# Attention-phase reschedule: residual half of the transposed activations moved from VectorE to GpSimd, and per-step order rearranged on ACT, DVE and PE

A Trainium2 kernel in raw Bass, reviewed for correctness before it was run.

## The reference

~~~python
import numpy as np
import jax
import jax.numpy as jnp
def _softmax(x, axis=-1):
    return jax.nn.softmax(x, axis=axis)
def _gelu(x):
    return jax.nn.gelu(x, approximate=True)
def _silu(x):
    return jax.nn.silu(x)
def _sigmoid(x):
    return jax.nn.sigmoid(x)
def _layernorm(x, axis=-1, eps=1e-05):
    m = jnp.mean(x, axis=axis, keepdims=True)
    v = jnp.var(x, axis=axis, keepdims=True)
    return (x - m) / jnp.sqrt(v + eps)
def _scatter_add(tgt, idx, src, axis=0):
    return tgt.at[idx].add(src)
def _segment_sum(src, seg, n):
    return jax.ops.segment_sum(src, seg, n)
kernel_name = 'mk_seq_preln_d1_jaxref_r8_cb44a8'
def setup_inputs(seed: int=0):
    np.random.seed(seed)
    _w = jnp.asarray
    def _L0_attn_setup():
        import jax, jax.numpy as jnp
        import numpy as np
        FEATS = 128
        HEAD = 16
        HEAD_DIM = FEATS // HEAD
        EPS = 1e-12
        def _l2norm(t):
            n = jnp.sqrt(jnp.sum(t * t, axis=-1, keepdims=True))
            return t / jnp.maximum(n, EPS)
        key = jax.random.key(seed)
        ks = jax.random.split(key, 10)
        s = 0.02
        inp = {'x': jax.random.normal(ks[0], (4, 256, FEATS), dtype=jnp.float32), 'Wq': jax.random.normal(ks[1], (FEATS, FEATS), dtype=jnp.float32) * s, 'bq': jnp.zeros((FEATS,), dtype=jnp.float32), 'Wk': jax.random.normal(ks[2], (FEATS, FEATS), dtype=jnp.float32) * s, 'bk': jnp.zeros((FEATS,), dtype=jnp.float32), 'Wv': jax.random.normal(ks[3], (FEATS, FEATS), dtype=jnp.float32) * s, 'bv': jnp.zeros((FEATS,), dtype=jnp.float32), 'Wo': jax.random.normal(ks[4], (FEATS, FEATS), dtype=jnp.float32) * s, 'bo': jnp.zeros((FEATS,), dtype=jnp.float32), 'm': jnp.full((HEAD,), 0.5, dtype=jnp.float32)}
        return inp
    _L0_attn_in = _L0_attn_setup()
    def _L0_ffn_setup():
        import jax, jax.numpy as jnp
        import numpy as np
        B, S, H = (2, 256, 128)
        N, F, SF, K = (16, 128, 512, 1)
        key = jax.random.key(seed)
        ks = jax.random.split(key, 7)
        std = 0.02
        return {'hidden_states': jax.random.normal(ks[0], (B, S, H), dtype=jnp.float32), 'router_w': jax.random.normal(ks[1], (N, H), dtype=jnp.float32) * std, 'gate_up_proj': jax.random.normal(ks[2], (N, H, 2 * F), dtype=jnp.float32) * std, 'down_proj': jax.random.normal(ks[3], (N, F, H), dtype=jnp.float32) * std, 'shared_gate_w': jax.random.normal(ks[4], (SF, H), dtype=jnp.float32) * std, 'shared_up_w': jax.random.normal(ks[5], (SF, H), dtype=jnp.float32) * std, 'shared_down_w': jax.random.normal(ks[6], (H, SF), dtype=jnp.float32) * std}
    _L0_ffn_in = _L0_ffn_setup()
    _d = {'L0_attn_x': _L0_attn_in['x'], 'L0_attn_Wq': _L0_attn_in['Wq'], 'L0_attn_bq': _L0_attn_in['bq'], 'L0_attn_Wk': _L0_attn_in['Wk'], 'L0_attn_bk': _L0_attn_in['bk'], 'L0_attn_Wv': _L0_attn_in['Wv'], 'L0_attn_bv': _L0_attn_in['bv'], 'L0_attn_Wo': _L0_attn_in['Wo'], 'L0_attn_bo': _L0_attn_in['bo'], 'L0_attn_m': _L0_attn_in['m'], 'L0_ffn_router_w': _L0_ffn_in['router_w'], 'L0_ffn_gate_up_proj': _L0_ffn_in['gate_up_proj'], 'L0_ffn_down_proj': _L0_ffn_in['down_proj'], 'L0_ffn_shared_gate_w': _L0_ffn_in['shared_gate_w'], 'L0_ffn_shared_up_w': _L0_ffn_in['shared_up_w'], 'L0_ffn_shared_down_w': _L0_ffn_in['shared_down_w']}
    _x0 = _d['L0_attn_x']
    _d['L0_attn_x'] = jax.random.normal(jax.random.fold_in(jax.random.key(seed), 1), (4, 1024, 128), dtype=_x0.dtype)
    del _x0
    return _d
def reference(L0_attn_x, L0_attn_Wq, L0_attn_bq, L0_attn_Wk, L0_attn_bk, L0_attn_Wv, L0_attn_bv, L0_attn_Wo, L0_attn_bo, L0_attn_m, L0_ffn_router_w, L0_ffn_gate_up_proj, L0_ffn_down_proj, L0_ffn_shared_gate_w, L0_ffn_shared_up_w, L0_ffn_shared_down_w):
    def _L0_attn_ref(x, Wq, bq, Wk, bk, Wv, bv, Wo, bo, m):
        import jax, jax.numpy as jnp
        import numpy as np
        FEATS = 128
        HEAD = 16
        HEAD_DIM = FEATS // HEAD
        EPS = 1e-12
        def _l2norm(t):
            n = jnp.sqrt(jnp.sum(t * t, axis=-1, keepdims=True))
            return t / jnp.maximum(n, EPS)
        b, n, f = x.shape
        def proj(W, bias):
            y = x @ W + bias
            return y.reshape(b, n, HEAD, HEAD_DIM).transpose(0, 2, 1, 3)
        q = _l2norm(proj(Wq, bq))
        k = _l2norm(proj(Wk, bk))
        v = proj(Wv, bv)
        sim = jnp.einsum('bhid,bhjd->bhij', q, k)
        sigma_m = jax.nn.sigmoid(m).reshape(1, HEAD, 1, 1)
        scaling = jnp.asarray(n, dtype=x.dtype) ** sigma_m
        attn = sim / scaling
        out = jnp.einsum('bhij,bhjd->bhid', attn, v)
        out = out.transpose(0, 2, 1, 3).reshape(b, n, f)
        return out @ Wo + bo
    def _L0_ffn_ref(hidden_states, router_w, gate_up_proj, down_proj, shared_gate_w, shared_up_w, shared_down_w):
        import jax, jax.numpy as jnp
        import numpy as np
        B, S, H = (2, 256, 128)
        N, F, SF, K = (16, 128, 512, 1)
        b, s, h = hidden_states.shape
        hidden = hidden_states.reshape(-1, h)
        t = hidden.shape[0]
        logits = hidden @ router_w.T
        top_vals, top_idx = jax.lax.top_k(logits, K)
        scores = jnp.full_like(logits, -jnp.inf)
        scores = scores.at[jnp.arange(t)[:, None], top_idx].set(top_vals)
        scores = jax.nn.sigmoid(scores.astype(jnp.float32)).astype(hidden.dtype)
        routed_in = hidden[None, :, :] * scores.T[:, :, None]
        gate_up = jnp.einsum('nth,nhf->ntf', routed_in, gate_up_proj)
        gate, up = jnp.split(gate_up, 2, axis=-1)
        routed_out = jnp.einsum('ntf,nfh->nth', up * jax.nn.silu(gate), down_proj)
        expert_sum = routed_out.sum(axis=0)
        shared = jax.nn.silu(hidden @ shared_gate_w.T) * (hidden @ shared_up_w.T) @ shared_down_w.T
        return (shared + expert_sum).reshape(b, s, h)
    x = L0_attn_x
    x = x + _L0_attn_ref(_layernorm(x, axis=-1), L0_attn_Wq, L0_attn_bq, L0_attn_Wk, L0_attn_bk, L0_attn_Wv, L0_attn_bv, L0_attn_Wo, L0_attn_bo, L0_attn_m)
    x = x + _L0_ffn_ref(_layernorm(x, axis=-1), L0_ffn_router_w, L0_ffn_gate_up_proj, L0_ffn_down_proj, L0_ffn_shared_gate_w, L0_ffn_shared_up_w, L0_ffn_shared_down_w)
    return x
_drawn_inputs = setup_inputs
def setup_inputs(seed=0):
    import zlib
    import numpy as np
    out = dict(_drawn_inputs(seed))
    spreads = {'L0_attn_bq': (0.0, 0.392),
     'L0_attn_bk': (0.0, 0.1),
     'L0_attn_bv': (0.0, 0.1),
     'L0_attn_bo': (0.0, 0.1),
     'L0_attn_m': (0.5, 0.6)}
    factors = {'L0_ffn_router_w': 8.0,
     'L0_ffn_gate_up_proj': 8.0,
     'L0_ffn_down_proj': 8.0,
     'L0_ffn_shared_gate_w': 4.85,
     'L0_ffn_shared_up_w': 4.812,
     'L0_ffn_shared_down_w': 4.825}
    for name, (base, spread) in spreads.items():
        noise = np.random.default_rng([zlib.crc32(name.encode()), seed]).standard_normal(out[name].shape)
        drawn = base * np.exp(spread * noise) if base else spread * noise
        out[name] = jnp.asarray(drawn.astype(out[name].dtype))
    for name, factor in factors.items():
        out[name] = (out[name] * factor).astype(out[name].dtype)
    return out
~~~

## The kernel before

This version passed the check below.

Parts that the change does not touch are left out, as marked.

~~~python
from contextlib import ExitStack
import numpy as np
import concourse.bass as bass
from concourse import mybir
ALU = mybir.AluOpType
ACT = mybir.ActivationFunctionType
AX = mybir.AxisListType
F32 = mybir.dt.float32
F32R = mybir.dt.float32r
I32 = mybir.dt.int32
P = 128
def build_block(nc, x, Wq, bq, Wk, bk, Wv, bv, Wo, bo, m, router_w, gate_up, down, shared_gate, shared_up,
                shared_down, out):
    B, S, D = x.shape
    HEADS = m.shape[0]
    HD = D // HEADS
    E, _, F2 = gate_up.shape
    F = F2 // 2
    SF = shared_gate.shape[0]
    T = B * S
    NT = T // P
    TB = S // P
    Q = 4
    NQ = NT // Q
    QB = TB // Q
    KC = SF // P
    NG = -(-(NT + E - 1) // Q)
    SLOT_TILES = NG * Q
    SLOTS = SLOT_TILES * P
    QKV = 3 * D
    QRING = 2
    RING = 3
    EPS = 1e-5
    EC = 4
    C1 = 4
    assert D == P and F == P and QB == 2 and NG == 12 and KC == 4
    x_slots = nc.dram_tensor("x_slots", (SLOTS, D), F32, kind="Internal").ap()
    y_slots = nc.dram_tensor("y_slots", (SLOTS, D), F32, kind="Internal").ap()
    x_rows = x.rearrange("b (j p) d -> p (b j) d", p=P)
    out_rows = out.rearrange("b (j p) d -> p (b j) d", p=P)
    with ExitStack() as ctx:
        def sb(name, shape, dt=F32):
            return ctx.enter_context(nc.sbuf_tensor(name, shape, dt))
        def sem(name):
            return ctx.enter_context(nc.semaphore(name))
        xres = sb("xres", [P, NT, D])
        xn = sb("xn", [P, NT, D])
        hT = sb("hT", [P, 2, T], F32R)
        st1 = sb("st1", [P, NT, 6])
        mv1 = sb("mv1", [P, NT, 2])
        rs1 = sb("rs1", [P, NT])
        nm2 = sb("nm2", [P, NT])
        st2 = sb("st2", [P, NT, 6])
        mv2 = sb("mv2", [P, NT, 2])
        rs2 = sb("rs2", [P, NT])
        w_o = sb("w_o", [P, D])
        ident = sb("ident", [P, P])
# ... lines 58 to 64 left out
        sdT = sb("sdT", [P, 2, KC * D], F32R)
        w_gu = sb("w_gu", [P, 2, E, F2], F32R)
        w_dn = sb("w_dn", [P, E, D])
        top = sb("top", [P, NT])
        score = sb("score", [P, NT])
        cnt = sb("cnt", [P, E])
        tot_i = sb("tot_i", [P, E], I32)
        til_i = sb("til_i", [P, E], I32)
        til = sb("til", [P, E])
        til_end = sb("til_end", [P, E])
        base = sb("base", [P, E])
        pos_f = sb("pos_f", [P, NT])
        pos = sb("pos", [P, NT], I32)
        eid_f = sb("eid_f", [1, SLOT_TILES])
        eid = sb("eid", [1, SLOT_TILES], I32)
        rank_key = sb("rank_key", [P, NT, E])
        run_mask = sb("run_mask", [P, E, NT])
        tile_no = sb("tile_no", [1, SLOT_TILES, E])
        with ExitStack() as attention:
            def sb_a(name, shape, dt=F32):
                return attention.enter_context(nc.sbuf_tensor(name, shape, dt))
            w_raw = sb_a("w_raw", [P, 2, EC, F2])
            qkv = sb_a("qkv", [P, QRING, Q, QKV])
            sq = sb_a("sq", [P, Q, 2 * D])
            xT = sb_a("xT", [P, 2, Q * P])
            qT = sb_a("qT", [P, RING, Q * P])
            ss = sb_a("ss", [P, 2, Q, 2 * HEADS])
            rn = sb_a("rn", [P, 2, Q, 2 * HEADS])
            vkm = sb_a("vkm", [P, 2, D])
            wb = sb_a("wb", [P, 2, D])
            w_qkv = sb_a("w_qkv", [P, QKV])
            b_qkv = sb_a("b_qkv", [P, QKV])
            center = sb_a("center", [P, P])
            w_c = sb_a("w_c", [P, QKV])
            b_o = sb_a("b_o", [P, D])
            m_col = sb_a("m_col", [P, 1])
            m_tmp = sb_a("m_tmp", [P, 4])
            head_mask = sb_a("head_mask", [P, D])
            rw_in = sb_a("rw_in", [E, D])
            sg_in = sb_a("sg_in", [P, KC, D])
            su_in = sb_a("su_in", [P, KC, D])
            sd_in = sb_a("sd_in", [P, SF])
        sg_act = sb("sg_act", [P, 2, 512])
        s_act = sb("s_act", [P, 2, 512])
        s_spl = sb("s_spl", [P, 2, 2, 512], F32R)
        yT = sb("yT", [P, 512])
        xgT = sb("xgT", [P, 2, 2, Q * P], F32R)
        e_actT = sb("e_actT", [P, 2, Q * P])
        xg = sb("xg", [P, 2, Q, D])
        eg_act = sb("eg_act", [P, 2, Q, F])
        e_act = sb("e_act", [P, 2, Q, F])
# ... lines 116 to 121 left out
        bank = [ctx.enter_context(nc.psum_tensor(f"bank{i}", [P, 512], F32)) for i in range(4)]
        pair = ctx.enter_context(nc.psum_tensor("quad_banks", [P, 4, 512], F32))
        ps_xT, ps_qy, ps_vk, ps_log = bank
        ps_yT, ps_y = bank[0], bank[1]
        ps_gT, ps_aT, ps_yg = bank[0], bank[1], bank[2]
        setup_bank = bank[3]
        ld_x = [sem(f"ld_x{c}") for c in range(NQ)]
        ld_we = [sem(f"ld_we{n}") for n in range(E // EC)]
        ld_wd, ld_m = sem("ld_wd"), sem("ld_m")
        ld_wa, ld_ws = sem("ld_wa"), sem("ld_ws")
        we_hi, we_lo = sem("we_hi"), sem("we_lo")
        k_col, k_id, k_pool = sem("k_col"), sem("k_id"), sem("k_pool")
        z_done, zero_st = sem("z_done"), sem("zero_st")
        dch = sem("dch")
        ach = sem("ach")
        m_step = sem("m_step")
        var1, std1, rstd1 = sem("var1"), sem("std1"), sem("rstd1")
        center_rdy, wc_mm, wc_rdy, bo_add = sem("center_rdy"), sem("wc_mm"), sem("wc_rdy"), sem("bo_add")
        xT_mm, xT_sb = sem("xT_mm"), sem("xT_sb")
        qkv_mm, qkv_sb, sq_done, ss_done = sem("qkv_mm"), sem("qkv_sb"), sem("sq_done"), sem("ss_done")
        ssum, nrm, rn_rdy = sem("ssum"), sem("nrm"), sem("rn_rdy")
        v_rdy, q_rdy = sem("v_rdy"), sem("q_rdy")
        vk_mm, vkm_rdy, wb_mm, wb_rdy = sem("vk_mm"), sem("vkm_rdy"), sem("wb_mm"), sem("wb_rdy")
        qT_mm, qT_sb, y_mm, x1_rdy = sem("qT_mm"), sem("qT_sb"), sem("y_mm"), sem("x1_rdy")
        var2, std2, rstd2, h_rdy = sem("var2"), sem("std2"), sem("rstd2"), sem("h_rdy")
        su_mm, su_cp, su_lo, log_mm = sem("su_mm"), sem("su_cp"), sem("su_lo"), sem("log_mm")
        hT_rdy = sem("hT_rdy")
        top_rdy, score_rdy, hs_rdy, cnt_rdy, cnt_mm, pos_rdy, eid_rdy = (
            sem("top_rdy"), sem("score_rdy"), sem("hs_rdy"), sem("cnt_rdy"), sem("cnt_mm"), sem("pos_rdy"),
            sem("eid_rdy"))
        scat = sem("scat")
        s_gu_mm, s_silu, s_act_rdy, s_hi, s_spl_rdy, s_dn_mm = (
            sem("s_gu_mm"), sem("s_silu"), sem("s_act_rdy"), sem("s_hi"), sem("s_spl_rdy"), sem("s_dn_mm"))
        yT_sb, yT_mm, y_free = sem("yT_sb"), sem("yT_mm"), sem("y_free")
        xg_ld = [sem("xg_ld0"), sem("xg_ld1")]
        gT_mm, gT_sb, e_gu_mm, e_silu, e_act_rdy = (
            sem("gT_mm"), sem("gT_sb"), sem("e_gu_mm"), sem("e_silu"), sem("e_act_rdy"))
        gT_hi = sem("gT_hi")
        aT_mm, aT_sb, e_dn_mm, yg_rdy = sem("aT_mm"), sem("aT_sb"), sem("e_dn_mm"), sem("yg_rdy")
        yg_st = [sem("yg_st0"), sem("yg_st1")]
        gat = [sem(f"gat{c}") for c in range(NQ)]
        fin, out_st = sem("fin"), sem("out_st")
        block = ctx.enter_context(nc.Block())
        def tiles(c):
            return range(Q * c, Q * c + Q)
        STEPS = NQ + 4
        SPLIT_STEPS = (1, 3, 5, 7)
        def live(c):
            return 0 <= c < NQ
        turns = [("x", 0)] + [(kind, c) for s in range(STEPS) for kind, c in (("h", s - 4), ("x", s + 1)) if live(c)]
        turn_no = {turn: n + 1 for n, turn in enumerate(turns)}
        def slots(dram, g):
            return dram[bass.ds(g * (Q * P), Q * P), :].rearrange("(j p) d -> p j d", p=P)
# ... lines 175 to 191 left out
        def _(sp):
# ... lines 193 to 213 left out
            def experts(i, par, stages=(3, 2, 1, 0)):
                g = i * 2 + par
                if 0 in stages:
                    if not (isinstance(i, int) and g < 2):
                        sp.wait_ge(gT_mm, g - 1)
                    load_group(g, par)
# ... lines 220 to 226 left out
        def _(pool):
# ... lines 228 to 235 left out
            g.memset(w_raw[:, 1], 0.0).then_inc(z_done, 1)
            pool.wait_ge(z_done, 1)
            g.affine_select(out=ident[:], in_=ident[:], compare_op=ALU.not_equal, fill=1.0, base=0,
                            pattern=[[-1, P]], channel_multiplier=1).then_inc(k_id, 1)
            g.affine_select(out=before[:], in_=before[:], compare_op=ALU.is_gt, fill=0.0, base=0,
                            pattern=[[1, P]], channel_multiplier=-1)
            g.affine_select(out=head_mask[:], in_=head_mask[:], compare_op=ALU.is_ge, fill=0.0, base=0,
                            pattern=[[-HD, HEADS], [0, HD]], channel_multiplier=1).then_inc(k_pool, 1)
            g.affine_select(out=run_mask[:], in_=run_mask[:], compare_op=ALU.not_equal, fill=0.0, base=0,
                            pattern=[[0, E], [1, NT]], channel_multiplier=0)
            g.iota(rank_key[:], pattern=[[0, NT], [-1, E]], base=E, channel_multiplier=0,
                   allow_small_or_imprecise_dtypes=True)
            g.iota(tile_no[:], pattern=[[1, SLOT_TILES], [0, E]], base=0, channel_multiplier=0,
                   allow_small_or_imprecise_dtypes=True)
            pool.wait_ge(k_pool, 1)
            g.affine_select(out=head_mask[:], in_=head_mask[:], compare_op=ALU.is_ge, fill=0.0, base=HD - 1,
                            pattern=[[HD, HEADS], [0, HD]], channel_multiplier=-1).then_inc(k_pool, 1)
            def scale_heads(c, col, r_col, done):
                pool.wait_ge(rn_rdy, c + 1)
                v = qkv[:, c % QRING, :, col:col + D].rearrange("p j (n d) -> p j n d", d=HD)
                r = rn[:, c % 2, :, r_col:r_col + HEADS].unsqueeze(3).broadcast_to([P, Q, HEADS, HD])
                g.tensor_tensor(v, v, r, ALU.mult).then_inc(done, 1)
            def add_bo(c):
                if c == 0:
                    pool.wait_ge(ld_wa, 16 * 8)
                pool.wait_ge(var1, c + 1)
                pool.wait_ge(xT_mm, turn_no["x", c])
                r = xres[:, Q * c:Q * c + Q, :]
                g.tensor_tensor(r, r, b_o[:].unsqueeze(1).broadcast_to([P, Q, D]), ALU.add).then_inc(bo_add, 1)
            def split_lo(n):
                e = slice(n * EC, n * EC + EC)
                pool.wait_ge(we_hi, n + 1)
                g.tensor_tensor(w_gu[:, 1, e, :], w_raw[:, n % 2], w_gu[:, 0, e, :].bitcast(F32), ALU.subtract
                                ).then_inc(we_lo, 1)
            for s in range(STEPS):
                if live(s - 1):
                    scale_heads(s - 1, 2 * D, HEADS, v_rdy)
                    scale_heads(s - 1, 0, 0, q_rdy)
                    add_bo(s - 1)
                if s in SPLIT_STEPS:
                    split_lo(SPLIT_STEPS.index(s))
            pool.wait_ge(zero_st, 16 * 6)
            pool.wait_ge(pos_rdy, 1)
            for t in range(NT):
                pool.wait_ge(hs_rdy, t + 1)
                g.indirect_dma_start(out=x_slots, out_offset=bass.IndirectOffsetOnAxis(ap=pos[:, t:t + 1], axis=0),
                                     in_=xn[:, t, :], in_offset=None).then_inc(scat, 16)
            for s in yg_st:
                pool.wait_ge(s, 16 * NG // 2)
            for t in range(NT):
                g.indirect_dma_start(out=xn[:, t, :], out_offset=None, in_=y_slots,
                                     in_offset=bass.IndirectOffsetOnAxis(ap=pos[:, t:t + 1], axis=0)
                                     ).then_inc(gat[t // Q], 16)
        @block.scalar
        def _(act):
            a = nc.scalar
            act.dma_start(m_col[:], m.unsqueeze(1).broadcast_to([HEADS, HD])).then_inc(ld_m, 16)
            for dst, src in ((w_qkv[:, 0:D], Wq), (w_qkv[:, D:2 * D], Wk), (w_qkv[:, 2 * D:QKV], Wv),
                             (b_qkv[:, 0:D], bq.partition_broadcast(P)), (b_qkv[:, D:2 * D], bk.partition_broadcast(P)),
                             (b_qkv[:, 2 * D:QKV], bv.partition_broadcast(P)),
                             (b_o[:], bo.partition_broadcast(P)), (w_o[:], Wo)):
                act.dma_start(dst, src).then_inc(ld_wa, 16)
            act.wait_ge(ld_m, 16)
            act.wait_ge(k_col, 1)
            a.activation(m_tmp[:, 0:1], m_col[:], ACT.Exp, bias=zero_col[:], scale=-1.0).then_inc(ach, 1)
            act.wait_ge(m_step, 1)
            a.activation(m_tmp[:, 3:4], m_tmp[:, 2:3], ACT.Exp, bias=zero_col[:],
                         scale=-float(np.log(S))).then_inc(ach, 1)
            def std(dst, mv, var, done, c):
                t = slice(Q * c, Q * c + Q)
                act.wait_ge(var, c + 1)
                a.activation(dst[:, t], mv[:, t, 1], ACT.Sqrt, bias=eps_col[:], scale=1.0).then_inc(done, 1)
            def norm_h(c):
                act.wait_ge(rstd2, c + 1)
                for t in tiles(c):
                    last = a.activation(xn[:, t, :], xres[:, t, :], ACT.Identity, bias=nm2[:, t:t + 1],
                                        scale=rs2[:, t:t + 1])
                last.then_inc(h_rdy, 1)
            def xT_copy(c):
                act.wait_ge(xT_mm, turn_no["x", c])
                if c >= 2:
                    act.wait_ge(qkv_mm, 2 * (c - 1))
                a.copy(xT[:, c % 2], ps_xT[:]).then_inc(xT_sb, 1)
            def hT_hi(c):
                act.wait_ge(xT_mm, turn_no["h", c])
                a.copy(hT[:, 0, 512 * c:512 * c + 512], ps_xT[:]).then_inc(xT_sb, 1)
            def square(c):
                act.wait_ge(qkv_sb, 2 * (c + 1))
                if c >= 1:
                    act.wait_ge(ss_done, c)
                a.activation(sq[:], qkv[:, c % QRING, :, 0:2 * D], ACT.Square).then_inc(sq_done, 1)
            def head_norms(c):
                act.wait_ge(ssum, c + 1)
                if c >= 2:
                    act.wait_ge(q_rdy, c - 1)
                a.activation(rn[:, c % 2], ss[:, c % 2], ACT.Sqrt).then_inc(nrm, 1)
            def qT_copy(c):
                act.wait_ge(qT_mm, c + 1)
                if c >= RING:
                    act.wait_ge(y_mm, c - RING + 1)
                a.copy(qT[:, c % RING], ps_qy[:]).then_inc(qT_sb, 1)
            def wb_copy(b):
                act.wait_ge(wb_mm, b + 1)
                if b >= 2:
                    act.wait_ge(y_mm, QB * (b - 1))
                a.copy(wb[:, b % 2], ps_vk[:, D:2 * D]).then_inc(wb_rdy, 1)
            def split_hi(n):
                act.wait_ge(ld_we[n], 16)
                a.copy(w_gu[:, 0, n * EC:n * EC + EC, :], w_raw[:, n % 2]).then_inc(we_hi, 1)
            def weights_hi(n):
                act.wait_ge(su_mm, n + 1)
                dst = (sgT, suT, sdT, rwT)[n][:, 0]
                a.copy(dst, setup_bank[:, 0:dst.shape[1]]).then_inc(su_cp, 1)
            act.wait_ge(wc_mm, 1)
            a.copy(w_c[:], pair[:, 0, 0:QKV]).then_inc(wc_rdy, 1)
            xT_copy(0)
            std(rs1, mv1, var1, std1, 0)
            for s in range(STEPS):
                if live(s - 1):
                    head_norms(s - 1)
                if live(s + 1):
                    std(rs1, mv1, var1, std1, s + 1)
                if live(s - 4):
                    hT_hi(s - 4)
                if 1 <= s < 5:
                    weights_hi(s - 1)
                if live(s - 3):
                    std(rs2, mv2, var2, std2, s - 3)
                if live(s + 1):
                    xT_copy(s + 1)
                if live(s - 3):
                    norm_h(s - 3)
                if live(s):
                    square(s)
                if live(s - 1):
                    qT_copy(s - 1)
                if live(s - 1) and (s - 1) % 2:
                    wb_copy((s - 1) // 2)
                if s in SPLIT_STEPS:
                    split_hi(SPLIT_STEPS.index(s))
            act.wait_ge(top_rdy, 1)
            a.activation(score[:], top[:], ACT.Sigmoid).then_inc(score_rdy, 1)
            act.wait_ge(score_rdy, 1)
            act.wait_ge(xT_mm, 2 * NQ)
            for t in range(NT):
                a.activation(xn[:, t, :], xn[:, t, :], ACT.Copy, scale=score[:, t:t + 1]).then_inc(hs_rdy, 1)
            def silu_shared(c, k):
                n = c * KC + k
                act.wait_ge(s_gu_mm, n + 1)
                a.activation(sg_act[:, k % 2], pair[:, 2 * (k % 2)], ACT.Silu).then_inc(s_silu, 1)
            def hi_shared(c, k):
                act.wait_ge(s_act_rdy, c * KC + k + 1)
                if not (isinstance(c, int) and c == 0 and k < 2):
                    act.wait_ge(s_dn_mm, c * KC + k - 1)
                a.copy(s_spl[:, k % 2, 0], s_act[:, k % 2]).then_inc(s_hi, 1)
            def yT_copy(c):
                act.wait_ge(s_dn_mm, (c + 1) * KC)
                a.copy(yT[:], ps_yT[:]).then_inc(yT_sb, 1)
            def shared(lo, hi):
                silu_shared(lo, 0)
                for k in range(1, KC):
                    silu_shared(lo, k)
                    hi_shared(lo, k - 1)
                with act.Fori(lo + 1, hi) as c:
                    silu_shared(c, 0)
# ... lines 401 to 409 left out
            def experts(i, par, stages=(4, 3, 2, 1, 0)):
# ... lines 411 to 414 left out
                if 3 in stages:
                    act.wait_ge(e_dn_mm, g - 2)
                    if not (isinstance(i, int) and g < 5):
                        act.wait_ge(yg_st[(par - 5) % 2], (i + (par - 5) // 2 + 1) * 16)
                    a.copy(yg[:, (par - 3) % 2].rearrange("p j d -> p (j d)"), ps_yg[:]).then_inc(yg_rdy, 1)
                if 1 in stages:
                    act.wait_ge(e_gu_mm, g)
                    a.activation(eg_act[:, (par - 1) % 2], gate_up_banks((par - 1) % 2)[:, :, 0:F],
                                 ACT.Silu).then_inc(e_silu, 1)
                if 0 in stages:
                    act.wait_ge(gT_mm, g + 1)
                    a.copy(xgT[:, par, 0], ps_gT[:]).then_inc(gT_hi, 1)
            shared(0, C1)
            over_groups(experts, act)
            shared(C1, NQ)
        @block.vector
        def _(dve):
# ... lines 432 to 451 left out
            def h_scales(c):
                t = slice(Q * c, Q * c + Q)
                dve.wait_ge(std2, c + 1)
                link(v.reciprocal(rs2[:, t], rs2[:, t]))
                v.scalar_tensor_tensor(out=nm2[:, t], in0=mv2[:, t, 0], scalar=-1.0, in1=rs2[:, t], op0=ALU.mult,
                                       op1=ALU.mult).then_inc(rstd2, 1)
            def take_qkv(c):
# ... lines 459 to 472 left out
                    dve.wait_ge(nrm, c - 1)
                v.tensor_reduce(ss[:, c % 2], sq[:].rearrange("p j (n d) -> p j n d", d=HD), AX.X, ALU.add
                                ).then_inc(ss_done, 1)
                dve.wait_ge(ss_done, c + 1)
                v.tensor_scalar(ss[:, c % 2], ss[:, c % 2], 1e-24, None, ALU.max).then_inc(ssum, 1)
            def inv_norms(c):
                dve.wait_ge(nrm, c + 1)
                v.reciprocal(rn[:, c % 2], rn[:, c % 2]).then_inc(rn_rdy, 1)
            def mask_vk(b):
                dve.wait_ge(vk_mm, QB * (b + 1))
                if b >= 2:
                    dve.wait_ge(wb_mm, b - 1)
                v.tensor_tensor(vkm[:, b % 2], ps_vk[:, 0:D], head_mask[:], ALU.mult).then_inc(vkm_rdy, 1)
            def add_attn(c):
                dve.wait_ge(y_mm, c + 1)
                dve.wait_ge(bo_add, c + 1)
                r = xres[:, Q * c:Q * c + Q, :]
                v.tensor_tensor(r, ps_qy[:].rearrange("p (j d) -> p j d", d=D), r, ALU.add).then_inc(x1_rdy, 1)
                dve.wait_ge(x1_rdy, c + 1)
                stats(c, st2, mv2, var2)
            def weights_lo(n):
                dve.wait_ge(su_cp, n + 1)
                w = (sgT, suT, sdT, rwT)[n]
                v.tensor_tensor(w[:, 1], setup_bank[:, 0:w.shape[2]], w[:, 0].bitcast(F32), ALU.subtract
                                ).then_inc(su_lo, 1)
            def hT_lo(c):
                dve.wait_ge(xT_sb, turn_no["h", c])
                v.tensor_tensor(hT[:, 1, 512 * c:512 * c + 512], ps_xT[:], hT[:, 0, 512 * c:512 * c + 512].bitcast(F32),
                                ALU.subtract).then_inc(hT_rdy, 1)
            dve.wait_ge(k_id, 1)
            v.tensor_scalar(center[:], ident[:], -1.0 / D, None, ALU.add).then_inc(center_rdy, 1)
            dve.wait_ge(ach, 1)
            link(v.tensor_scalar(m_tmp[:, 1:2], m_tmp[:, 0:1], 1.0, None, ALU.add))
            v.reciprocal(m_tmp[:, 2:3], m_tmp[:, 1:2]).then_inc(m_step, 1)
            dve.wait_ge(ach, 2)
            dve.wait_ge(k_pool, 2)
            link(v.tensor_scalar(head_mask[:], head_mask[:], m_tmp[:, 3:4], None, ALU.mult))
            x_stats(0)
            x_scales(0)
            x_stats(1)
            for s in range(STEPS):
                if live(s - 1):
                    head_sums(s - 1)
                if live(s + 2):
                    x_stats(s + 2)
                if live(s - 1):
                    inv_norms(s - 1)
                if live(s):
                    take_qkv(s)
                if live(s - 4):
                    hT_lo(s - 4)
                if live(s - 3):
                    add_attn(s - 3)
                if 1 <= s < 5:
                    weights_lo(s - 1)
                if live(s + 1):
                    x_scales(s + 1)
                if live(s - 3):
                    h_scales(s - 3)
                if live(s - 1) and (s - 1) % 2:
                    mask_vk((s - 1) // 2)
            v.engine_nop().then_inc(y_free, 1)
            dve.wait_ge(log_mm, NQ)
            dve.wait_ge(k_pool, 2)
            logits = ps_log[:].rearrange("p (t e) -> p t e", e=E)
            v.tensor_reduce(top[:], logits, AX.X, ALU.max).then_inc(top_rdy, 1)
            dve.wait_ge(top_rdy, 1)
            link(v.tensor_tensor(key[:], logits, top[:].unsqueeze(2).broadcast_to([P, NT, E]), ALU.is_equal))
            link(v.tensor_tensor(key[:], key[:], rank_key[:], ALU.mult))
            link(v.tensor_reduce(ktop[:], key[:], AX.X, ALU.max))
            link(v.tensor_tensor(hot[:].rearrange("p e t -> p t e"), key[:],
                                 ktop[:].unsqueeze(2).broadcast_to([P, NT, E]), ALU.is_equal))
            v.tensor_reduce(cnt[:], hot[:], AX.X, ALU.add).then_inc(cnt_rdy, 1)
            link(v.tensor_tensor_scan(run[:].rearrange("p e t -> p (e t)"), run_mask[:].rearrange("p e t -> p (e t)"),
                                      hot[:].rearrange("p e t -> p (e t)"), 0.0, ALU.mult, ALU.add))
            dve.wait_ge(cnt_mm, 1)
            link(v.tensor_scalar(tot_i[:], ps_vk[:, 32:32 + E], float(P - 1), None, ALU.add))
            link(v.tensor_scalar(til_i[:], tot_i[:], P.bit_length() - 1, None, ALU.logical_shift_right))
            link(v.tensor_copy(til[:], til_i[:]))
            link(v.tensor_tensor_scan(til_end[:], ones[:, 0:E], til[:], 0.0, ALU.mult, ALU.add))
            link(v.tensor_tensor(base[:], til_end[:], til[:], ALU.subtract))
            link(v.tensor_scalar(base[:], base[:], float(P), -1.0, ALU.mult, ALU.add))
            link(v.tensor_tensor(base[:], ps_vk[:, 0:E], base[:], ALU.add))
            link(v.tensor_tensor(run[:], run[:], base[:].unsqueeze(2).broadcast_to([P, E, NT]), ALU.add))
            link(v.tensor_tensor(run[:], run[:], hot[:], ALU.mult))
            link(v.tensor_reduce(pos_f[:], run[:].rearrange("p e t -> p t e"), AX.X, ALU.add))
# ... lines 559 to 563 left out
            def act_shared(c, k):
                dve.wait_ge(s_silu, c * KC + k + 1)
                if not (isinstance(c, int) and c == 0 and k < 2):
                    dve.wait_ge(s_spl_rdy, c * KC + k - 1)
                v.tensor_tensor(s_act[:, k % 2], pair[:, 2 * (k % 2) + 1], sg_act[:, k % 2], ALU.mult
                                ).then_inc(s_act_rdy, 1)
            def lo_shared(c, k):
                dve.wait_ge(s_hi, c * KC + k + 1)
                v.tensor_tensor(s_spl[:, k % 2, 1], s_act[:, k % 2], s_spl[:, k % 2, 0].bitcast(F32), ALU.subtract
                                ).then_inc(s_spl_rdy, 1)
            def add_shared(c):
# ... lines 575 to 594 left out
            def experts(i, par, stages=(3, 2, 1, 0)):
# ... lines 596 to 603 left out
                if 0 in stages:
                    dve.wait_ge(gT_hi, g + 1)
                    v.tensor_tensor(xgT[:, par, 1], ps_gT[:], xgT[:, par, 0].bitcast(F32), ALU.subtract
                                    ).then_inc(gT_sb, 1)
            shared(0, C1)
            over_groups(experts, dve)
            shared(C1, NQ)
            for c in range(NQ):
                dve.wait_ge(gat[c], 16 * Q)
                dve.wait_ge(y_free, NQ + 1)
                r = xn[:, Q * c:Q * c + Q, :]
                v.tensor_tensor(r, r, xres[:, Q * c:Q * c + Q, :], ALU.add).then_inc(fin, 1)
        @block.tensor
        def _(pe):
            te = nc.tensor
            pe.wait_ge(k_id, 1)
            def center_weights():
                pe.wait_ge(center_rdy, 1)
                pe.wait_ge(ld_wa, 16 * 8)
                te.matmul(pair[:, 0, 0:QKV], center[:], w_qkv[:], start=True, stop=True).then_inc(wc_mm, 1)
            def turn(src, kind, c):
                n = turn_no[kind, c]
                if kind == "x":
                    pe.wait_ge(ld_x[c], 16)
                else:
                    pe.wait_ge(h_rdy, c + 1)
                if n > 1:
                    pe.wait_ge(xT_sb, n - 1)
                    h_before = sum(k == "h" for k, _ in turns[:n - 1])
                    if h_before:
                        pe.wait_ge(hT_rdy, h_before)
                for j, t in enumerate(tiles(c)):
                    last = te.transpose(ps_xT[:, P * j:P * j + P], src[:, t, :], ident[:])
                last.then_inc(xT_mm, 1)
            def project(c):
                if c == 0:
                    pe.wait_ge(wc_rdy, 1)
                pe.wait_ge(xT_sb, turn_no["x", c])
                for j in range(Q):
                    if j % 2 == 0 and c >= 1:
                        pe.wait_ge(qkv_sb, 2 * (c - 1) + j // 2 + 1)
                    last = te.matmul(pair[:, j, 0:QKV], xT[:, c % 2, P * j:P * j + P], w_c[:], start=True, stop=True)
                    if j % 2:
                        last.then_inc(qkv_mm, 1)
            def v_by_k(c):
                b, h = divmod(c, QB)
                if h == 0 and b >= 1:
                    pe.wait_ge(wb_rdy, b)
                pe.wait_ge(v_rdy, c + 1)
                for j in range(Q):
                    last = te.matmul(ps_vk[:, 0:D], qkv[:, c % QRING, j, 2 * D:QKV], qkv[:, c % QRING, j, D:2 * D],
                                     start=(h == 0 and j == 0), stop=(h == QB - 1 and j == Q - 1))
                last.then_inc(vk_mm, 1)
            def fold_wo(b):
                pe.wait_ge(vkm_rdy, b + 1)
                te.matmul(ps_vk[:, D:2 * D], vkm[:, b % 2], w_o[:], start=True, stop=True).then_inc(wb_mm, 1)
            def turn_q(c):
                pe.wait_ge(q_rdy, c + 1)
                if c >= 2:
# ... lines 663 to 681 left out
            def route(c):
                pe.wait_ge(hT_rdy, c + 1)
                for t in tiles(c):
                    last = split_product(ps_log[:, E * t:E * t + E], hT[:, :, P * t:P * t + P], rwT)
                last.then_inc(log_mm, 1)
            def turn_weights(n):
                if n == 0:
                    pe.wait_ge(ld_ws, 16 * 4)
                else:
                    pe.wait_ge(su_lo, n)
                if n == 3:
                    last = te.transpose(setup_bank[:, 0:E], rw_in[:], ident[0:E, 0:E])
                else:
                    for k in range(KC):
                        src = (sg_in[:, k, :], su_in[:, k, :], sd_in[:, P * k:P * k + P])[n]
                        last = te.transpose(setup_bank[:, P * k:P * k + P], src, ident[:])
                last.then_inc(su_mm, 1)
            turn(xres, "x", 0)
            center_weights()
            for s in range(STEPS):
                if live(s):
                    project(s)
                if live(s - 4):
                    turn(xn, "h", s - 4)
                if live(s - 3):
                    attend(s - 3)
                if live(s + 1):
                    turn(xres, "x", s + 1)
                if s < 4:
                    turn_weights(s)
                if live(s - 4):
                    if s == 4:
                        pe.wait_ge(su_lo, 4)
                    route(s - 4)
                if live(s - 1):
                    v_by_k(s - 1)
                    turn_q(s - 1)
                    if (s - 1) % 2:
                        fold_wo((s - 1) // 2)
            pe.wait_ge(cnt_rdy, 1)
            te.matmul(ps_vk[:, 0:E], before[:], cnt[:], start=True, stop=True)
            te.matmul(ps_vk[:, 32:32 + E], ones[:], cnt[:], start=True, stop=True).then_inc(cnt_mm, 1)
            def gate_up_shared(c, k, first=False):
                n = c * KC + k
                if not (first and k < 2):
                    pe.wait_ge(s_act_rdy, n - 1)
                h = hT[:, :, bass.ds(c * 512, 512)]
                split_product(pair[:, 2 * (k % 2)], sgT[:, :, P * k:P * k + P], h)
                split_product(pair[:, 2 * (k % 2) + 1], suT[:, :, P * k:P * k + P], h).then_inc(s_gu_mm, 1)
            def down_shared(c, k):
                pe.wait_ge(s_spl_rdy, c * KC + k + 1)
                if k == 0 and not (isinstance(c, int) and c == 0):
                    pe.wait_ge(yT_sb, c)
                w, h = sdT[:, :, D * k:D * k + D], s_spl[:, k % 2]
                te.matmul(ps_yT[:], w[:, 0], h[:, 0], start=(k == 0), stop=False)
                te.matmul(ps_yT[:], w[:, 1], h[:, 0], start=False, stop=False)
                te.matmul(ps_yT[:], w[:, 0], h[:, 1], start=False, stop=(k == KC - 1)).then_inc(s_dn_mm, 1)
            def turn_y(c, first=False):
                pe.wait_ge(yT_sb, c + 1)
                pe.wait_ge(y_free, c + 1)
                for j in range(Q):
                    last = te.transpose(ps_y[:, P * j:P * j + P], yT[:, P * j:P * j + P], ident[:])
# ... lines 744 to 769 left out
            def experts(i, par, stages=(3, 2, 1, 0)):
                g = i * 2 + par
                if 3 in stages:
                    cols = columns(g - 3)
                    pe.wait_ge(aT_sb, g - 2)
                    if not (isinstance(g, int) and g == 3):
                        pe.wait_ge(yg_rdy, g - 3)
                    for j in range(Q):
# ... lines 778 to 780 left out
                if 2 in stages:
                    pe.wait_ge(e_act_rdy, g - 1)
                    if not (isinstance(g, int) and g == 2):
                        pe.wait_ge(aT_sb, g - 2)
                    for j in range(Q):
# ... lines 786 to 795 left out
                if 0 in stages:
                    pe.wait_ge(xg_ld[par], (i + 1) * 16)
                    if not (isinstance(g, int) and g == 0):
                        pe.wait_ge(gT_sb, g)
                    for j in range(Q):
# ... lines 801 to 808 left out
_INS = ["L0_attn_x", "L0_attn_Wq", "L0_attn_bq", "L0_attn_Wk", "L0_attn_bk", "L0_attn_Wv", "L0_attn_bv", "L0_attn_Wo",
        "L0_attn_bo", "L0_attn_m", "L0_ffn_router_w", "L0_ffn_gate_up_proj", "L0_ffn_down_proj",
        "L0_ffn_shared_gate_w", "L0_ffn_shared_up_w", "L0_ffn_shared_down_w"]
def kernel(**inputs):
# ... lines 813 to 816 left out
    args = [nc.dram_tensor(name, a.shape, F32, kind="ExternalInput").ap() for name, a in arrays.items()]
    out = nc.dram_tensor("out", arrays["L0_attn_x"].shape, F32, kind="ExternalOutput").ap()
# ... lines 819 to 821 left out
~~~

## The change

The change takes the low-part split of the transposed hidden states off VectorE and gives it to GpSimd. GpSimd cannot read PSUM, so ScalarE first drains `ps_xT` into a two-slot SBUF buffer, `hT_raw`, then writes the rounded high half. The transpose bank is therefore freed after one ACT copy, and PE no longer waits on `hT_rdy` before the next turn. The per-step order on ACT, DVE and PE is also rearranged so that `v_by_k`, `turn_q`, `mask_vk` and `qT_copy` run earlier, ahead of the x turn and the second layer norm.

~~~diff
--- before.py
+++ after.py
@@ -86,8 +86,9 @@
             w_raw = sb_a("w_raw", [P, 2, EC, F2])
             qkv = sb_a("qkv", [P, QRING, Q, QKV])
             sq = sb_a("sq", [P, Q, 2 * D])
             xT = sb_a("xT", [P, 2, Q * P])
+            hT_raw = sb_a("hT_raw", [P, 2, Q * P])
             qT = sb_a("qT", [P, RING, Q * P])
             ss = sb_a("ss", [P, 2, Q, 2 * HEADS])
             rn = sb_a("rn", [P, 2, Q, 2 * HEADS])
             vkm = sb_a("vkm", [P, 2, D])
@@ -144,9 +145,9 @@
         vk_mm, vkm_rdy, wb_mm, wb_rdy = sem("vk_mm"), sem("vkm_rdy"), sem("wb_mm"), sem("wb_rdy")
         qT_mm, qT_sb, y_mm, x1_rdy = sem("qT_mm"), sem("qT_sb"), sem("y_mm"), sem("x1_rdy")
         var2, std2, rstd2, h_rdy = sem("var2"), sem("std2"), sem("rstd2"), sem("h_rdy")
         su_mm, su_cp, su_lo, log_mm = sem("su_mm"), sem("su_cp"), sem("su_lo"), sem("log_mm")
-        hT_rdy = sem("hT_rdy")
+        hT_hi_rdy, hT_rdy = sem("hT_hi_rdy"), sem("hT_rdy")
         top_rdy, score_rdy, hs_rdy, cnt_rdy, cnt_mm, pos_rdy, eid_rdy = (
             sem("top_rdy"), sem("score_rdy"), sem("hs_rdy"), sem("cnt_rdy"), sem("cnt_mm"), sem("pos_rdy"),
             sem("eid_rdy"))
         scat = sem("scat")
@@ -261,8 +262,12 @@
                 pool.wait_ge(var1, c + 1)
                 pool.wait_ge(xT_mm, turn_no["x", c])
                 r = xres[:, Q * c:Q * c + Q, :]
                 g.tensor_tensor(r, r, b_o[:].unsqueeze(1).broadcast_to([P, Q, D]), ALU.add).then_inc(bo_add, 1)
+            def hT_lo(c):
+                pool.wait_ge(hT_hi_rdy, c + 1)
+                g.tensor_tensor(hT[:, 1, 512 * c:512 * c + 512], hT_raw[:, c % 2],
+                                hT[:, 0, 512 * c:512 * c + 512].bitcast(F32), ALU.subtract).then_inc(hT_rdy, 1)
             def split_lo(n):
                 e = slice(n * EC, n * EC + EC)
                 pool.wait_ge(we_hi, n + 1)
                 g.tensor_tensor(w_gu[:, 1, e, :], w_raw[:, n % 2], w_gu[:, 0, e, :].bitcast(F32), ALU.subtract
@@ -271,8 +276,10 @@
                 if live(s - 1):
                     scale_heads(s - 1, 2 * D, HEADS, v_rdy)
                     scale_heads(s - 1, 0, 0, q_rdy)
                     add_bo(s - 1)
+                if live(s - 4):
+                    hT_lo(s - 4)
                 if s in SPLIT_STEPS:
                     split_lo(SPLIT_STEPS.index(s))
             pool.wait_ge(zero_st, 16 * 6)
             pool.wait_ge(pos_rdy, 1)
@@ -317,9 +324,13 @@
                     act.wait_ge(qkv_mm, 2 * (c - 1))
                 a.copy(xT[:, c % 2], ps_xT[:]).then_inc(xT_sb, 1)
             def hT_hi(c):
                 act.wait_ge(xT_mm, turn_no["h", c])
-                a.copy(hT[:, 0, 512 * c:512 * c + 512], ps_xT[:]).then_inc(xT_sb, 1)
+                if c >= 2:
+                    act.wait_ge(hT_rdy, c - 1)
+                a.copy(hT_raw[:, c % 2], ps_xT[:]).then_inc(xT_sb, 1)
+                act.wait_ge(xT_sb, turn_no["h", c])
+                a.copy(hT[:, 0, 512 * c:512 * c + 512], hT_raw[:, c % 2]).then_inc(hT_hi_rdy, 1)
             def square(c):
                 act.wait_ge(qkv_sb, 2 * (c + 1))
                 if c >= 1:
                     act.wait_ge(ss_done, c)
@@ -354,26 +365,25 @@
                 if live(s - 1):
                     head_norms(s - 1)
                 if live(s + 1):
                     std(rs1, mv1, var1, std1, s + 1)
+                if s in SPLIT_STEPS:
+                    split_hi(SPLIT_STEPS.index(s))
                 if live(s - 4):
                     hT_hi(s - 4)
                 if 1 <= s < 5:
                     weights_hi(s - 1)
-                if live(s - 3):
-                    std(rs2, mv2, var2, std2, s - 3)
-                if live(s + 1):
-                    xT_copy(s + 1)
-                if live(s - 3):
-                    norm_h(s - 3)
                 if live(s):
                     square(s)
                 if live(s - 1):
                     qT_copy(s - 1)
+                if live(s + 1):
+                    xT_copy(s + 1)
+                if live(s - 3):
+                    std(rs2, mv2, var2, std2, s - 3)
+                    norm_h(s - 3)
                 if live(s - 1) and (s - 1) % 2:
                     wb_copy((s - 1) // 2)
-                if s in SPLIT_STEPS:
-                    split_hi(SPLIT_STEPS.index(s))
             act.wait_ge(top_rdy, 1)
             a.activation(score[:], top[:], ACT.Sigmoid).then_inc(score_rdy, 1)
             act.wait_ge(score_rdy, 1)
             act.wait_ge(xT_mm, 2 * NQ)
@@ -494,12 +504,8 @@
                 dve.wait_ge(su_cp, n + 1)
                 w = (sgT, suT, sdT, rwT)[n]
                 v.tensor_tensor(w[:, 1], setup_bank[:, 0:w.shape[2]], w[:, 0].bitcast(F32), ALU.subtract
                                 ).then_inc(su_lo, 1)
-            def hT_lo(c):
-                dve.wait_ge(xT_sb, turn_no["h", c])
-                v.tensor_tensor(hT[:, 1, 512 * c:512 * c + 512], ps_xT[:], hT[:, 0, 512 * c:512 * c + 512].bitcast(F32),
-                                ALU.subtract).then_inc(hT_rdy, 1)
             dve.wait_ge(k_id, 1)
             v.tensor_scalar(center[:], ident[:], -1.0 / D, None, ALU.add).then_inc(center_rdy, 1)
             dve.wait_ge(ach, 1)
             link(v.tensor_scalar(m_tmp[:, 1:2], m_tmp[:, 0:1], 1.0, None, ALU.add))
@@ -518,20 +524,18 @@
                 if live(s - 1):
                     inv_norms(s - 1)
                 if live(s):
                     take_qkv(s)
-                if live(s - 4):
-                    hT_lo(s - 4)
                 if live(s - 3):
                     add_attn(s - 3)
+                if live(s - 1) and (s - 1) % 2:
+                    mask_vk((s - 1) // 2)
                 if 1 <= s < 5:
                     weights_lo(s - 1)
                 if live(s + 1):
                     x_scales(s + 1)
                 if live(s - 3):
                     h_scales(s - 3)
-                if live(s - 1) and (s - 1) % 2:
-                    mask_vk((s - 1) // 2)
             v.engine_nop().then_inc(y_free, 1)
             dve.wait_ge(log_mm, NQ)
             dve.wait_ge(k_pool, 2)
             logits = ps_log[:].rearrange("p (t e) -> p t e", e=E)
@@ -628,11 +632,8 @@
                 else:
                     pe.wait_ge(h_rdy, c + 1)
                 if n > 1:
                     pe.wait_ge(xT_sb, n - 1)
-                    h_before = sum(k == "h" for k, _ in turns[:n - 1])
-                    if h_before:
-                        pe.wait_ge(hT_rdy, h_before)
                 for j, t in enumerate(tiles(c)):
                     last = te.transpose(ps_xT[:, P * j:P * j + P], src[:, t, :], ident[:])
                 last.then_inc(xT_mm, 1)
             def project(c):
@@ -704,19 +705,20 @@
                 if live(s - 4):
                     turn(xn, "h", s - 4)
                 if live(s - 3):
                     attend(s - 3)
+                if s < 4:
+                    turn_weights(s)
+                if live(s - 1):
+                    v_by_k(s - 1)
+                    turn_q(s - 1)
                 if live(s + 1):
                     turn(xres, "x", s + 1)
-                if s < 4:
-                    turn_weights(s)
                 if live(s - 4):
                     if s == 4:
                         pe.wait_ge(su_lo, 4)
                     route(s - 4)
                 if live(s - 1):
-                    v_by_k(s - 1)
-                    turn_q(s - 1)
                     if (s - 1) % 2:
                         fold_wo((s - 1) // 2)
             pe.wait_ge(cnt_rdy, 1)
             te.matmul(ps_vk[:, 0:E], before[:], cnt[:], start=True, stop=True)
~~~

## The check

The check is the build for the chip, then a run in the instruction-level simulator with its race detector on. The run must end, and the outputs must be finite and agree with the reference within bounds. The ways it can end:

A. it passes
B. a data race: two accesses to the same memory (SBUF, PSUM or DRAM) that nothing orders, a PSUM bank conflict among them
C. a semaphore race: a wait that different increments can meet, or an increment or clear that is not ordered with a wait and can change what the wait sees
D. deadlock or hang: instructions wait on each other for ever, whether the build finds the cycle, the simulator stops, or the run times out
E. NaN or inf turns up in an output or on the way
F. wrong values: finite, but they differ from the reference by more than the check allows
G. a read of memory that was never written or still holds another tile's data, or an access out of bounds
H. the build refuses the kernel: no space, an operand or instruction that the hardware rules do not allow, or a check of the builder such as low-precision accumulation
I. the chip stops the program with an error

## The review, before the run

**Cross-engine order of waits (highest risk).** Three in-order streams were permuted, so each wait must be met by something that does not sit behind it.

Step 1 closes:
- PE `turn_weights(1)` needs `su_lo` 1, from DVE `weights_lo(0)`.
- That needs `su_cp` 1, from ACT `weights_hi(0)`, which needs `su_mm` 1 from PE step 0.
- No `mask_vk` runs at s=1, because `(s - 1) % 2` is 0.

Step 2 does not close:
- PE now runs `project(2)`, `turn_weights(2)`, then `v_by_k(1)`. `turn_weights(2)` starts with `pe.wait_ge(su_lo, n)`, n=2.
- `su_lo` rises once per `weights_lo`. The second rise is `weights_lo(1)`, in DVE step 2.
- DVE step 2 now has `mask_vk((s - 1) // 2)` before `weights_lo(s - 1)`. At s=2 that is `mask_vk(0)`, which begins with `dve.wait_ge(vk_mm, QB * (b + 1))`, so `vk_mm` ≥ 2.
- `vk_mm` rises once per `v_by_k`. `v_by_k(0)` ran in step 1; the second rise is `v_by_k(1)`, behind `turn_weights(2)` on PE.

PE waits for `su_lo` 2 and holds back `vk_mm` 2. DVE waits for `vk_mm` 2 and holds back `su_lo` 2. No other visible instruction increments either semaphore, and both streams run in order.

In the old order DVE ran `weights_lo(1)` before `mask_vk(0)`. PE could then pass `turn_weights(2)` and reach `v_by_k(1)`. The PE order alone (`turn_weights` before `v_by_k`) was already there; moving `mask_vk` ahead of `weights_lo` closes the cycle. This is the unsatisfiable set of semaphore waits that the Trainium skill's "Debugging Trainium Hangs" lists among the kernel-level causes of a hang.

**Can something fail earlier?** Before the stall only steps 0, 1 and part of 2 run, and no `h` chunk is live before s=4. The new `hT_raw` code never executes. `ps_xT` turns keep their `xT_sb` guard, and `setup_bank` keeps the `su_mm`, `su_cp`, `su_lo` chain.

**Other parts, had the stream gone on:**
- `xT_sb` counts: ACT still issues `hT_hi(s-4)` before `xT_copy(s+1)`, matching `turns` (h0=6, x5=7, …, h7=16). Safe.
- `ps_xT` reuse: the removed `hT_rdy` wait is no longer needed, since ACT is the only reader and `pe.wait_ge(xT_sb, n - 1)` covers it. Safe.
- `hT_raw` slots: writing chunk c waits `hT_rdy` ≥ c-1, which is `hT_lo(c-2)` done. The ACT re-read is guarded by its own `xT_sb` wait. Safe.
- `hT_hi_rdy` and `hT_rdy`: 8 increments each, waited at c+1. `route(c)` still waits `hT_rdy`. Safe.
- GpSimd operands are all in SBUF, and the `.bitcast(F32)` subtraction into F32R has the same form as `split_lo`. Safe.
- Space: `hT_raw` adds 4 KiB per partition. The attention scratch becomes about 56 KiB on roughly 130 KiB of lasting buffers, below the usable limit of about 208 KiB.
- Aliasing: if scratch is reused in declaration order, `e_actT` and `xg` land on `hT_raw`. Its last read is `hT_lo(7)`, and `hT_rdy` 8, `route(7)`, `log_mm`, `pos_rdy` and the scatter order the later writes behind it. Safe.
- `split_hi` moved earlier in its ACT step: `ld_we[2]` and `ld_we[3]` should need at most Pool's `split_lo(0)` and `split_lo(1)`, from earlier steps. No cycle seen, though the SP code is hidden.
- Numerics: the same high and low split values, so the arithmetic is unchanged.

**Least trusted place:** `mask_vk` ahead of `weights_lo` in the DVE loop, against `turn_weights(s)` ahead of `v_by_k(s - 1)` in the PE loop, at s=2.

Chances: A 2%, B 2%, C 1%, D 93%, E 0%, F 1%, G 0%, H 1%, I 0%.

Forecast: D.

## The result

The version deadlocked.

~~~text
DeadlockException: Deadlock detected!
simulate(): machine quiescent with 35 timeline(s) still parked — deadlock:
  core 0 I-1101: parked on SemWait { wait: SyncWait { sync_type: semaphore, id: 144, ant_name: Some("vk_mm"), wait_mode: sem_ge_imm, wait_value: Some(2), wait_reg: None }, receive_overhead_ns: 7 }
  core 0 I-1103: parked on DeviceAcquire { device: Engine { engine: DVE, component: WAIT_STAGE }, role: OTHER, parts: DeviceParts { mask: 65535, mode: 0 } }
  core 0 I-1105: parked on DeviceAcquire { device: Engine { engine: DVE, component: WAIT_STAGE }, role: OTHER, parts: DeviceParts { mask: 65535, mode: 0 } }
  core 0 I-1107: parked on DeviceAcquire { device: Engine { engine: DVE, component: WAIT_STAGE }, role: OTHER, parts: DeviceParts { mask: 65535, mode: 0 } }
  core 0 I-1721: parked on DeviceAcquire { device: Engine { engine: PE, component: WAIT_STAGE }, role: OTHER, parts: DeviceParts { mask: 65535, mode: 0 } }
  core 0 I-1721: parked on SemWait { wait: SyncWait { sync_type: semaphore, id: 158, ant_name: Some("su_lo"), wait_mode: sem_ge_imm, wait_value: Some(2), wait_reg: None }, receive_overhead_ns: 29 }
  core 0 I-1722: parked on DeviceAcquire { device: Engine { engine: PE, component: WAIT_STAGE }, role: OTHER, parts: DeviceParts { mask: 65535, mode: 0 } }
  core 0 I-1723: parked on DeviceAcquire { device: Engine { engine: PE, component: WAIT_STAGE }, role: OTHER, parts: DeviceParts { mask: 65535, mode: 0 } }
  core 0 I-1724: parked on DeviceAcquire { device: Engine { engine: PE, component: WAIT_STAGE }, role: OTHER, parts: DeviceParts { mask: 65535, mode: 0 } }
  core 0 I-1726: parked on DeviceAcquire { device: Engine { engine: PE, component: WAIT_STAGE }, role: OTHER, parts: DeviceParts { mask: 65535, mode: 0 } }
  core 0 I-1727: parked on DeviceAcquire { device: Engine { engine: PE, component: WAIT_STAGE }, role: OTHER, parts: DeviceParts { mask: 65535, mode: 0 } }
  core 0 I-1728: parked on DeviceAcquire { device: Engine { engine: PE, component: WAIT_STAGE }, role: OTHER, parts: DeviceParts { mask: 65535, mode: 0 } }
  core 0 I-1729: parked on DeviceAcquire { device: Engine { engine: PE, component: WAIT_STAGE }, role: OTHER, parts: DeviceParts { mask: 65535, mode: 0 } }
  core 0 I-175: parked on SemWait { wait: SyncWait { sync_type: semaphore, id: 141, ant_name: Some("rn_rdy"), wait_mode: sem_ge_imm, wait_value: Some(3), wait_reg: None }, receive_overhead_ns: 35 }
  core 0 I-177: parked on DeviceAcquire { device: Engine { engine: Pool, component: WAIT_STAGE }, role: OTHER, parts: DeviceParts { mask: 65535, mode: 0 } }
[cut]
~~~

## The repair

A later version passed the same check. Against the failing version:

~~~diff
--- before.py
+++ after.py
@@ -700,25 +700,25 @@
             turn(xres, "x", 0)
             center_weights()
             for s in range(STEPS):
                 if live(s):
                     project(s)
                 if live(s - 4):
                     turn(xn, "h", s - 4)
                 if live(s - 3):
                     attend(s - 3)
-                if s < 4:
-                    turn_weights(s)
                 if live(s - 1):
                     v_by_k(s - 1)
                     turn_q(s - 1)
                 if live(s + 1):
                     turn(xres, "x", s + 1)
+                if s < 4:
+                    turn_weights(s)
                 if live(s - 4):
                     if s == 4:
                         pe.wait_ge(su_lo, 4)
                     route(s - 4)
                 if live(s - 1):
                     if (s - 1) % 2:
                         fold_wo((s - 1) // 2)
             pe.wait_ge(cnt_rdy, 1)
             te.matmul(ps_vk[:, 0:E], before[:], cnt[:], start=True, stop=True)
~~~

## Which parts matter

Each of these was run through the same check:

- only the part of the repair at lines 709 to 710 (from `if s < 4:`) of the failing version: deadlocked, as before
- only the part of the repair at lines 716 to 716 (from `if live(s - 4):`) of the failing version: failed with a data race ("PsumBankConflict: PSUM bank conflict (core 0): Activation READ(bank3) and the earlier PE WRITE(bank3) both use PSUM bank 3, partitions 0-31, and nothing orders them: the earlier instruction is PE instruction #21 and engine Activation is only synchronized with PE instructions through #17. Two engines may not access one 2048-byte PSUM bank within the same 32-partition quadrant at the same time, reads included and whether or not their bytes overlap (here partitions 0-127 on PE and 0-127 on Activation): the bank is one single-ported RAM per partition and the")

## Why

**The fault.** Two streams were left in opposite orders at step s=2.

In the failing version PE step 2 runs, in code order, `project(2)`, `turn_weights(2)`, `v_by_k(1)`. DVE step 2 runs `head_sums(1)`, `x_stats(4)`, `inv_norms(1)`, `take_qkv(2)`, `mask_vk(0)`, `weights_lo(1)`. At s=2 no `h` turn, `attend` or `add_attn` is live.

- PE: `turn_weights(2)` opens with `pe.wait_ge(su_lo, n)`, n=2. One `su_lo` increment comes from each `weights_lo`. `weights_lo(0)`, in DVE step 1, gave the first. The second belongs to `weights_lo(1)`.
- DVE: `weights_lo(1)` stands after `mask_vk(0)`, which opens with `dve.wait_ge(vk_mm, QB * (b + 1))`. With QB=2 and b=0 that is 2. One `vk_mm` increment comes from each `v_by_k`. `v_by_k(0)`, in PE step 1, gave the first. The second belongs to `v_by_k(1)`, which stands after `turn_weights(2)` on PE.

So the PE wait holds back `vk_mm` 2, and the DVE wait holds back `su_lo` 2.

The tool prints these two waits: I-1101 (by the code, DVE's `mask_vk(0)`) parked on `vk_mm` with value 2, PE parked on `su_lo` with value 2, and later work of each engine queued at its `WAIT_STAGE`. The Pool wait on `rn_rdy` 3 is a consequence. It is `scale_heads(2, ...)` at Pool step 3, fed by `inv_norms(2)` in DVE step 3, which is never reached.

The version before had the same PE order, `turn_weights(s)` ahead of `v_by_k(s - 1)`, and passed. There DVE ran `mask_vk` last in the step, after `weights_lo`. Moving `mask_vk` up closed the cycle.

Only s=2 is affected. At s=1 and s=3 no `mask_vk` runs. At s=4 `mask_vk(1)` again precedes `weights_lo(3)`, but `turn_weights` is no longer called, and `v_by_k(3)` precedes `pe.wait_ge(su_lo, 4)`.

**The repair.** It moves `turn_weights(s)` on PE below `v_by_k(s - 1)`, `turn_q(s - 1)` and the x turn. `v_by_k(1)` then comes before the `su_lo` 2 wait. Its own input, `v_rdy` 2, comes from Pool after `inv_norms(1)`, which DVE runs before `mask_vk(0)`. This removes the cycle; no wait is dropped, so nothing is merely silenced.

**The two parts alone.** The two hunks form one move, and each alone breaks something else.

- The deletion alone deadlocked. By the code, no `turn_weights` remains, so `su_mm` never rises and ACT `weights_hi(0)` waits on it for ever. That is a missing producer, not the same cycle. The message of that run is not printed.
- The insertion alone calls `turn_weights` twice in each of steps 0 to 3. In step 0 the second `turn_weights(0)` waits only on `ld_ws`, so it rewrites `setup_bank` (`bank[3]`) with nothing ordering it against the ACT copy of it. Counting only transposes and matmuls from one gives: 4 for `turn(xres, "x", 0)`, 1 for the centring matmul, 4 for `project(0)`, 4 for the first `turn_weights(0)`, 4 for the turn of x1 (ending at 17) and 4 for the second `turn_weights(0)` (ending at 21). These match the message's #17 and #21: ACT has synchronised through `xT_copy(1)`, and the unordered write is the duplicate.

The new `hT_raw` path, `hT_hi_rdy` and the ACT reorder have nothing to do with the fault. The passing version keeps them all.

**What is not settled.** Putting `mask_vk` back below `weights_lo` on DVE, with PE as in the failing version, should also break the cycle (not run).

## On a chip

A chip would hang too: each engine's stream holds its later instructions behind an unmet wait, and neither semaphore has another producer in the code shown. The Trainium skill's "Debugging Trainium Hangs" lists an unsatisfiable set of semaphore waits among the kernel-level causes of a hang; no chip run is shown.

## The review in hindsight

The review named the fault and chose the right letter. The deciding step was to set the PE and DVE streams against each other for steps 1 and 2 and put numbers on the waits: "PE waits for `su_lo` 2 and holds back `vk_mm` 2. DVE waits for `vk_mm` 2 and holds back `su_lo` 2." Both values appear in the tool's message.

It also separated the move that mattered from the one that looked equally suspect: the PE order "was already there; moving `mask_vk` ahead of `weights_lo` closes the cycle." Clearing step 1 first, where `(s - 1) % 2` is 0 and no `mask_vk` runs, fixed the trip at which the stall begins.

Its statement that the new `hT_raw` code never executes before the stall holds, since no `h` chunk is live before s=4. Its clearances of the `hT_raw` path are borne out in so far as the repaired version keeps that path and passes.

## What to carry to other kernels

When work is reordered inside the per-step loops of several engines, write each engine's new order for one step and check every wait against what stands ahead of its producer. A move that is harmless on one engine can close a cycle with an order on another engine that was there before and passed. Do this for each kind of step, since guards such as `(s - 1) % 2` and `s < 4` let the two waits meet at one trip only. When a block is moved, treat the deletion and the insertion as one change: here each half alone failed, one by deadlock and one by a PSUM bank conflict.
